# A change to a kernel

A Trainium2 kernel in raw Bass. Each change is traced through the code before it is run; then its result is given, and at the end why.

## The inputs

From the reference program:

~~~python
kernel_name = 'mk_flamingo_gated_d2_seqx_r8_8b44d5'
~~~

The reference program's inputs, by name, type and shape:

~~~text
x: float32 [8, 128, 256]
ctx_2048: float32 [8, 128, 256]
g_xattn: float32 [2]
g_ffn: float32 [2]
L0_xattn_ssm_kernel: float32 [16, 256]
L0_xattn_D: float32 [16]
L0_ffn_gate_w: float32 [32, 256]
L0_ffn_w_gate_up: float32 [32, 256, 352]
L0_ffn_w_down: float32 [32, 176, 256]
L0_ffn_ws_gate_up: float32 [256, 704]
L0_ffn_ws_down: float32 [352, 256]
L1_xattn_encoding: float32 [2, 1, 1, 256, 8]
L1_xattn_Wq: float32 [128, 128]
L1_xattn_bq: float32 [128]
L1_xattn_Wk: float32 [128, 128]
L1_xattn_bk: float32 [128]
L1_xattn_Wv: float32 [128, 128]
L1_xattn_bv: float32 [128]
L1_xattn_Wm: float32 [128, 128]
L1_xattn_bm: float32 [128]
L1_ffn_router_w: float32 [256, 8]
L1_ffn_Wa: float32 [8, 256, 128]
L1_ffn_Wb: float32 [8, 128, 256]
~~~

## The kernel

This version passes the check below. Parts that the changes do not touch are left out, as marked.

~~~python
from contextlib import ExitStack
import concourse.bass as bass
from concourse import mybir
F32 = mybir.dt.float32
BF16 = mybir.dt.bfloat16
I32 = mybir.dt.int32
ALU = mybir.AluOpType
ACT = mybir.ActivationFunctionType
AX = mybir.AxisListType.X
B, S, L = 8, 128, 256
P = 128
LB = L // P
T = B * S
NH, HD = 16, 8
PAIRS = HD * HD
E0, TOPK0, CAP, NG, TG, INTER = 32, 6, 48, 8, 3, 176
# ... lines 17 to 19 left out
SLOTC = 64
KT0 = E0 * SLOTC // P
SH = 2 * INTER
SHF = [(0, 128), (128, 128), (256, 96)]
# ... lines 24 to 30 left out
def build(nc, x, ctx_in, g_xattn, g_ffn, ssm, dskip, gate_w, wgu, wdn, wsgu, wsdn, enc,
          wq, bq, wk, bk, wv, bv, wm, bm, rw, wa, wb, out):
    es = ExitStack()
    with es:
        def sb(name, shape, dt=F32):
            return es.enter_context(nc.sbuf_tensor(name, shape, dt))
        def sem(name):
            return es.enter_context(nc.semaphore(name))
# ... lines 39 to 43 left out
        XN = sb("XN", [P, B, L])
        CTX = sb("CTX", [P, B, L])
        XNT = CTX[:, :, :].rearrange("p b l -> p (b l)").rearrange("p (k t) -> p k t", k=LB)
        R1 = sb("R1", [P, 8192])
        R2 = sb("R2", [P, 16384])
        V9 = sb("V9", [P, LB, B, NH, HD + 1])
        FQ = sb("FQ", [P, 2, L])
        SHW = sb("SHW", [P, LB, 2 * SH])
        SHD = sb("SHD", [P, 3, L])
        SA = sb("SA", [P, 3, T])
        WG = sb("WG", [P, NRING, LB, 2 * INTER])
        WD = sb("WD", [P, NRING, 2, L])
        IDF = sb("IDF", [P, P])
# ... lines 57 to 59 left out
        WST = R1[:, 0:512].rearrange("p (w n) -> p w n", w=4)
        WT = sb("WT", [P, 4, P])
        PWT = sb("PWT", [P, 2, P])
        BST = R1[0:6, 512:640]
        BT = sb("BT", [P, 6])
        BVB = sb("BVB", [P, P])
        GW = sb("GW", [E0, L])
        GT = sb("GT", [P, LB, E0])
        RW = sb("RW", [P, LB, E1])
        GR = sb("GR", [P, 4])
# ... lines 70 to 85 left out
        PS = es.enter_context(nc.psum_tensor("PS", [P, 8, 512], F32))
# ... lines 87 to 89 left out
        KT = r2(0, 2048, "p (k c) -> p k c", k=LB * B)
        QT = r2(2048, 2048, "p (k c) -> p k c", k=LB * B)
# ... lines 92 to 94 left out
        CR = r2(12288, 2048, "p (b k n) -> p b k n", b=B, k=LB)
        OL = r2(14336, 2048, "p (k c) -> p k c", k=LB * B)
        def rope_views(base):
            return dict(a=base[:, 0:512], b=base[:, 512:1024],
                        parts=base[:, 1024:1792].bitcast(BF16).rearrange("p (s n) -> p s n", s=3))
        KR = rope_views(SA[:, :, :].rearrange("p s n -> p (s n)")[:, 0:1024 + 768])
        EB = SA[:, 2, 0:512].rearrange("p (k f c) -> p k f c", k=LB, f=2)
        OH = R1[:, :].bitcast(BF16).rearrange("p (b e c) -> p b e c", b=B, e=E0)
# ... lines 103 to 106 left out
        base = [0]
# ... lines 108 to 129 left out
        SELB = sb("SELB", [P, B, E0], BF16)
        RH = sb("RH", [P, B, KT0, 8], BF16)
        IX = sb("IX", [P, KT0], I32)
        WS = sb("WS", [P, KT0])
        TH = sb("TH", [P, 2, 256])
        A1 = sb("A1", [P, 512])
# ... lines 136 to 142 stand in the diff
        KST = stacks(R1[:, 0:4096], r2(8192, 2048))
        QST = stacks(R1[:, 4096:8192], r2(10240, 2048))
        QR = rope_views(WD[:, :, :, :].rearrange("p s f n -> p (s f n)"))
# ... lines 146 to 179 left out
        ld_ctx, ld_x, ld_ssm, ld_w, ld_enc, ld_g, ld_sh = (sem(n) for n in (
            "ld_ctx", "ld_x", "ld_ssm", "ld_w", "ld_enc", "ld_g", "ld_sh"))
        ld_exp = [sem(f"ld_exp{i}") for i in range(NRING)]
        kpad_out, ld_tt, const_ok, kpad_ok = (sem(n) for n in ("kpad_out", "ld_tt", "const_ok", "kpad_ok"))
        cr_ok = sem("cr_ok")
        dve_step, act_step, pool_step = sem("dve_step"), sem("act_step"), sem("pool_step")
        job_pe, job_act = sem("job_pe"), sem("job_act")
        kv_ready, conv_done, z_done, ol_done = sem("kv_ready"), sem("conv_done"), sem("z_done"), sem("ol_done")
        kp_pe, kp_free, kp_parts, kp_out = sem("kp_pe"), sem("kp_free"), sem("kp_parts"), sem("kp_out")
        cast_in, cast_out = sem("cast_in"), sem("cast_out")
        enc_ok, f_ok = sem("enc_ok"), sem("f_ok")
        ln_var, ln_pow, ln_ok = sem("ln_var"), sem("ln_pow"), sem("ln_ok")
        ot_pe, ot_x = sem("ot_pe"), sem("ot_x")
        rows_out, zrow_out = sem("rows_out"), sem("zrow_out")
        xt_pe, xt_act = sem("xt_pe"), sem("xt_act")
        lg_pe, ss_ok, ex_ok, selb_ok, pos_pe = (sem(n) for n in ("lg_pe", "ss_ok", "ex_ok", "selb_ok", "pos_pe"))
        sh_pe, sh_th, sh_act = sem("sh_pe"), sem("sh_th"), sem("sh_act")
        oh_ok, oht_pe, oht_ok, ix_pe, ix_ok = (sem(n) for n in ("oh_ok", "oht_pe", "oht_ok", "ix_pe", "ix_ok"))
        xg_in = [sem(f"xg_in{i}") for i in range(4)]
        xb_pe, xb_act, gu_pe, th_ok, at_ok, y_pe, y_ok = (sem(n) for n in (
            "xb_pe", "xb_act", "gu_pe", "th_ok", "at_ok", "y_pe", "y_ok"))
        mo_pe, mo_x = sem("mo_pe"), sem("mo_x")
        qp_pe, qp_free, qp_parts = sem("qp_pe"), sem("qp_free"), sem("qp_parts")
        qp_out = [sem(f"qp_out{c}") for c in range(B // 2)]
        st_in = [sem(f"st_in{s}") for s in range(3)]
        kst_one = sem("kst_one")
        s_pe, s_max, ms_ok, mt_pe, mr_ok = (sem(n) for n in ("s_pe", "s_max", "ms_ok", "mt_pe", "mr_ok"))
        mrow_in, st_pe, p_ok, pv_pe = (sem(n) for n in ("mrow_in", "st_pe", "p_ok", "pv_pe"))
        on_ok, ont_pe, ot_ok, wm_pe, x3_ok = (sem(n) for n in ("on_ok", "ont_pe", "ot_ok", "wm_pe", "x3_ok"))
        ots_ok, on_pe, tmp_ok, v32_ok, nq_ok, bmg_ok = (sem(n) for n in (
            "ots_ok", "on_pe", "tmp_ok", "v32_ok", "nq_ok", "bmg_ok"))
        ld_ab, c_ok, ct_pe, ct_ok, sele_ok = (sem(n) for n in ("ld_ab", "c_ok", "ct_pe", "ct_ok", "sele_ok"))
        ss4_ok, ex4_ok = sem("ss4_ok"), sem("ex4_ok")
# ... lines 213 to 218 stand in the diff
        QBANK = (6, 4, 0, 2)
        NJ = 16
# ... lines 221 to 229 stand in the diff
            sp.wait_ge(kpad_out, 16)
            tap = bass.AP(tensor=kpad_d, offset=1, ap=[[1, P], [P + L, NH], [1, L]])
            sp.dma_start(TT, tap).then_inc(ld_tt, 16)
# ... lines 233 to 243 stand in the diff
                sp.wait_ge(y_pe, (e - NRING) // 2 + 1)
                sp.dma_start(WG[:, e % NRING, :, :], wgu[e].rearrange("(k p) f -> p k f", p=P))\
                  .then_inc(ld_exp[e % NRING], 16)
                sp.dma_start(WD[0:HI, e % NRING, :, :], wdn[e].rearrange("(k p) n -> p k n", p=HI))\
                  .then_inc(ld_exp[e % NRING], 16)
            sp.wait_ge(y_pe, KT0)
            sp.dma_start(WA, wa.rearrange("e (k p) r -> p e k r", p=P)).then_inc(ld_ab, 16)
            sp.dma_start(WB, wb.rearrange("e p n -> p e n")).then_inc(ld_ab, 16)
            def stack(b):
                if b >= 3:
                    sp.wait_ge(pv_pe, (NH // 4) * (b - 2))
                else:
                    sp.wait_ge(kst_one, b + 1)
# ... lines 257 to 262 left out
            def maxrow(b):
                sp.wait_ge(mr_ok, b + 1)
# ... lines 265 to 267 left out
            for c in range(QC):
                if c == QC - 1:
                    maxrow(0)
                sp.wait_ge(qp_parts, c + 1)
                cols = slice(c * 512, c * 512 + 512)
                sp.dma_start(qparts_d.ap().rearrange("s p n -> p s n")[:, 0:3, cols], QR["parts"]).then_inc(qp_out[c], 16)
                sp.dma_start(qparts_d.ap().rearrange("s p n -> p s n")[:, 3:5, cols], QR["parts"][:, 0:2, :])\
                  .then_inc(qp_out[c], 16)
                if c == 0:
                    sp.wait_ge(kp_out, 16 * QC)
                    sp.wait_ge(qp_out[c], 32)
                    stack(0)
                    stack(1)
            sp.wait_ge(qp_out[1], 32)
            stack(2)
            for b in range(B):
                if b + 1 < B:
                    maxrow(b + 1)
                if b + 3 < B:
                    sp.wait_ge(qp_out[(b + 3) // 2], 32)
                    stack(b + 3)
            for c in range(2):
                sp.wait_ge(o_ok, 2 * c + 2)
                sp.dma_start(out.rearrange("b s l -> s b l")[:, 4 * c:4 * c + 4, :], X[:, 4 * c:4 * c + 4, :])\
                  .then_inc(out_dma, 16)
            sp.wait_ge(out_dma, 32)
            sp.wait_ge(zrow_out, 16)
        @block.gpsimd
        def _(pool):
            n = [0]
            def done(ins):
                n[0] += 1
                ins.then_inc(pool_step, 1)
                pool.wait_ge(pool_step, n[0])
            done(pool.memset(IDF[:, :], 0.0))
            done(pool.affine_select(out=IDF[:, :], in_=IDF[:, :], compare_op=ALU.not_equal, fill=1.0,
# ... lines 304 to 312 stand in the diff
                pool.wait_ge(ln_var, rk[0])
                pool.wait_ge(const_ok, 2)
                r, v, t = RSB[:, a:z], RSA[:, a:z], RS[:, a:z]
                done(pool.tensor_tensor(r, v, MH[:, a:z], ALU.pow))
                done(pool.tensor_tensor(t, r, r, ALU.mult))
                done(pool.tensor_tensor(t, t, v, ALU.mult))
# ... lines 319 to 325 stand in the diff
                    pool.wait_ge(conv_done, h - 3)
                head = KT[:, :, h * HD:h * HD + HD]
                pool.tensor_tensor(KV[:, h % 4, :].rearrange("p (k j i) -> p k j i", j=HD, i=HD),
                                   head.unsqueeze(3).to_broadcast([P, LB * B, HD, HD]),
                                   head.unsqueeze(2).to_broadcast([P, LB * B, HD, HD]),
                                   ALU.mult).then_inc(kv_ready, 1)
                if h == 3:
                    done(pool.memset(UPB[:, :], 0.0))
                    done(pool.affine_select(out=UPB[:, :], in_=UPB[:, :], compare_op=ALU.is_ge, fill=1.0,
                                            base=0, pattern=[[-1, P]], channel_multiplier=1))
# ... lines 336 to 338 left out
                if h == 5:
# ... lines 340 to 344 left out
                    pool.affine_select(out=LTG[:, :, :], in_=LTG[:, :, :], compare_op=ALU.is_ge, fill=1.0,
                                       base=0, pattern=[[-1, NG], [1, NG]], channel_multiplier=0)\
                        .then_inc(const_ok, 1)
                if h == 7:
# ... lines 349 to 353 left out
                    for s in range(3):
                        done(pool.affine_select(out=SELE[:, :, :], in_=SELE[:, :, :], compare_op=ALU.not_equal,
                                                fill=1.0, base=-s * E1, pattern=[[-1, E1], [0, P]],
                                                channel_multiplier=1))
                    pool.memset(V9[:, :, :, :, HD:HD + 1], 1.0).then_inc(const_ok, 1)
                if h == 9:
# ... lines 360 to 366 stand in the diff
            for k in range(KT0):
                if k >= 4:
# ... lines 369 to 372 left out
            pool.wait_ge(oht_pe, KT0)
# ... lines 374 to 391 left out
            for b in range(B):
                pool.wait_ge(tmp_ok, b + 1)
                pool.tensor_tensor(X[:, b, :], X[:, b, :], TMP, ALU.add).then_inc(x3_ok, 1)
                if b + 2 < B:
                    padded(b + 2)
                root(b, b + 1)
                if b == B - 2:
                    root(0, HB)
# ... lines 400 to 407 stand in the diff
                src = v.rearrange(half, t=2, s=NH)
                dst = BST[2 * i + 1:2 * i + 2, :].rearrange("p (a t s) -> p a t s", t=2, s=NH)
                for t in range(2):
                    act.dma_start(dst[:, :, t, :], src[:, 1 - t, :].rearrange("(o a) s -> o a s", o=1))\
                       .then_inc(ld_w, 16)
            act.dma_start(BST[4:5, :], bv.rearrange("(a n) -> a n", a=1)).then_inc(ld_w, 16)
            act.dma_start(BST[5:6, :], bm.rearrange("(a n) -> a n", a=1)).then_inc(ld_w, 16)
# ... lines 415 to 441 stand in the diff
            job(BT[:, :], PS[:, 0, 0:6])
            job(GT[:, :, :].rearrange("p k e -> p (k e)"), PS[:, 1, 0:2 * E0])
            act.wait_ge(job_act, 12)
            for i, w in enumerate((0, 2)):
                src = WT[:, w, :].rearrange("p (a t s) -> p a t s", t=2, s=NH)
                dst = PWT[:, i, :].rearrange("p (a t s) -> p a t s", t=2, s=NH)
                for t in range(2):
# ... lines 449 to 470 stand in the diff
                if k >= 2:
                    act.wait_ge(gu_pe, k - 1)
                act.activation(XB[:, k % 2, :, :], PS[:, 1, 0:256], ACT.Copy).then_inc(xb_act, 1)
                act.wait_ge(oht_pe, k + 1)
                act.activation(OHT[:, k, :], PS[:, 6 + k % 2, :].bitcast(BF16), ACT.Copy).then_inc(oht_ok, 1)
                act.wait_ge(gu_pe, k + 1)
                if k >= 2:
                    act.wait_ge(at_ok, k - 1)
                act.activation(TH[0:HI, k % 2, :], PS[0:HI, 2 + k % 2, 0:256], ACT.Tanh, scale=0.5)\
                    .then_inc(th_ok, 1)
            for c in range(QC):
                casts(QR["parts"], QR["a"], QC + c, None)
            sc = 1.0 / float(HD) ** 0.5
            act.wait_ge(bmg_ok, 1)
            def exps(G):
                act.wait_ge(st_pe, G + 1)
                if G >= 4:
                    act.wait_ge(pv_pe, (G - 4) // 2 + 1)
                act.activation(PX[:, G % 4].rearrange("p h m n -> p (h m n)"),
                               PS[:, 2 * (G % 2):2 * (G % 2) + 2, :].rearrange("p a n -> p (a n)"),
                               ACT.Exp, scale=sc).then_inc(p_ok, 1)
            def heads4(Q):
# ... lines 493 to 496 left out
                act.activation(OTS[:, b % 2, q, :], PS[:, 6, 0:L], ACT.Copy).then_inc(ots_ok, 1)
            def turned(b):
# ... lines 499 to 501 left out
                act.activation(OT, PS[:, 7, 0:L], ACT.Copy).then_inc(ot_ok, 1)
# ... lines 503 to 508 left out
            def xturned(b):
                act.wait_ge(xt_pe, 4 + b + 1)
                act.activation(XNT[:, :, b * P:b * P + P], PS[:, 3 if b == B - 1 else 7, 0:L].rearrange("p (k t) -> p k t", k=LB), ACT.Copy)\
                    .then_inc(xt_act, 1)
                if b >= 1:
                    act.wait_ge(nq_ok, b)
                act.activation(SQ, XN[:, b, :], ACT.Square, accum_out=NQ[:, b:b + 1]).then_inc(nq_ok, 1)
# ... lines 516 to 530 left out
            def ctturned(c):
                act.wait_ge(ct_pe, c + 1)
                act.activation(CPT[:, c * 512:c * 512 + 512], PS[0:24, 3, :].bitcast(BF16)[:, c * 512:c * 512 + 512],
                               ACT.Copy).then_inc(ct_ok, 1)
# ... lines 535 to 540 left out
            for u in range(2 * E1):
# ... lines 542 to 544 left out
                act.activation(CB[:, u % 2, :], bank(6 + u % 2), ACT.Copy).then_inc(cb_ok, 1)
# ... lines 546 to 552 left out
        def _(pe):
            pe.wait_ge(const_ok, 1)
            jn = [0]
            def job(parts, waits=()):
                if jn[0] >= 2:
                    pe.wait_ge(job_act, jn[0] - 1)
                last = None
                for f in parts:
                    last = f(jn[0] % 2)
                last.then_inc(job_pe, 1)
                jn[0] += 1
            def turn(src, off, idn=IDF, m=P):
                w = src.shape[0]
                return lambda bk_: pe.transpose(PS[0:m, bk_, off:off + w], src, idn[0:w, 0:w])
            pe.wait_ge(cr_ok, 1)
# ... lines 568 to 583 stand in the diff
                    pe.wait_ge(ld_tt, 16)
                if h >= 2:
                    pe.wait_ge(z_done, h - 1)
                b0 = 2 + 2 * (h % 2)
                pe.matmul(PS[:, b0, :], TT[:, h, 0:P], KV[:, h % 4, 0:512], start=True, stop=True)
                pe.matmul(PS[:, b0 + 1, :], TT[:, h, P:L], KV[:, h % 4, 0:512], start=True, stop=False)
                pe.matmul(PS[:, b0 + 1, :], TT[:, h, 0:P], KV[:, h % 4, 512:1024], start=False, stop=True)\
                    .then_inc(conv_done, 1)
            def rope_mm(c, w, src, sem_pe, sem_free, b0):
# ... lines 593 to 596 left out
                pe.matmul(PS[:, b0 + 1, :], PWT[:, w // 2, :], rhs, start=True, stop=True).then_inc(sem_pe, 1)
            def vproj(g):
                lb, b0 = divmod(4 * g, B)
                fs = []
                for i in range(4):
                    fs.append(lambda bk_, i=i: pe.matmul(PS[:, bk_, i * P:i * P + P],
                                                         CTX[:, b0 + i, lb * P:lb * P + P], WT[:, 1, :],
                                                         start=True, stop=True))
# ... lines 605 to 610 stand in the diff
                    rope_mm(h // 3, 0, CTX, kp_pe, kp_free, 6)
                if h >= 1 and h % 3 == 2 and h // 3 < 4:
                    vproj(h // 3)
            pe.wait_ge(ol_done, NH)
            for g in range(4):
                pe.wait_ge(z_done, NH)
                for i in range(4):
# ... lines 618 to 649 stand in the diff
                                         SHW[:, k, half * SH + f0:half * SH + f0 + m],
                                         XNT[:, k, n2 * 512:n2 * 512 + 512], start=(k == 0), stop=(k == 1))
                last.then_inc(sh_pe, 1)
            shared(0)
            shared(1)
# ... lines 655 to 658 left out
            for k in range(1, B):
                last = pe.matmul(PS[:, 1, k * E0:256], ONB[:, :], flat[:, 0:(B - k) * E0], start=False,
                                 stop=True, skip_group_check=True)
# ... lines 662 to 672 stand in the diff
                    pe.wait_ge(oht_ok, k - 1)
                dst = PS[:, 6 + k % 2, :].bitcast(BF16)
                for b in range(B):
                    last = pe.transpose(dst[:, b * P:b * P + P],
                                        OH[:, b, 2 * k:2 * k + 2, :].rearrange("p e c -> p (e c)"), IDB[:, :])
# ... lines 678 to 710 left out
            pe.wait_ge(sh_act, 6)
# ... lines 712 to 735 left out
            pe.wait_ge(oht_ok, KT0)
            pe.wait_ge(th_ok, KT0)
            for b in range(B):
# ... lines 739 to 741 left out
                for k in range(KT0):
                    if b == 0:
                        pe.wait_ge(y_ok, k + 1)
                    for s in range(3):
                        last = pe.matmul(o, OHT[:, k, b * P:b * P + P], Y[:, k, s, :], start=False,
                                         stop=(k == KT0 - 1 and s == 2))
                    if b == B - 2 and k % 4 == 3:
                        smax(k // 4)
                    if b == B - 1 and k % 2 == 1:
                        smax(4 + k // 2)
# ... lines 752 to 758 stand in the diff
                if b >= 2:
                    pe.wait_ge(ot_ok, b - 1)
                pe.transpose(PS[0:96, 7, 0:64].bitcast(BF16), MS.rearrange("p s n -> p (s n)"), IDB[:, :])\
                    .then_inc(mt_pe, 1)
            def scores(G):
                b, g = divmod(G, UN)
# ... lines 765 to 786 left out
            def back(b, n):
# ... lines 788 to 790 left out
                elif b >= 2:
                    pe.wait_ge(xt_act, 4 + b - 1)
# ... lines 793 to 799 left out
            def outturn(b):
                pe.wait_ge(on_ok, 2 * b + 2)
                for n in range(LB):
                    last = pe.transpose(PS[:, 7, n * P:n * P + P], ON[:, n].rearrange("p d h -> p (d h)"), IDF[:, :])
                last.then_inc(ont_pe, 1)
            def project(b):
                pe.wait_ge(ot_ok, b + 1)
                if b + 2 < B:
# ... lines 808 to 814 stand in the diff
                last.then_inc(xt_pe, 1)
            q = list(range(EARLY, B * NH))
# ... lines 817 to 823 stand in the diff
            pe.wait_ge(qp_free, QC)
            for b in range(B):
                for g in range(UN):
# ... lines 827 to 846 left out
            def logits(c):
                for b in range(c * HB, c * HB + HB):
                    pe.wait_ge(xt_act, 4 + b + 1)
# ... lines 850 to 852 left out
                last.then_inc(lg_pe, 1)
            def ctturn(c):
                pe.wait_ge(c_ok, c + 1)
                if c == 1:
                    pe.wait_ge(xt_act, 4 + B)
                dst = PS[0:3 * E1, 3, :].bitcast(BF16)
# ... lines 859 to 869 left out
            def weights(u):
# ... lines 871 to 873 left out
                if u == 1:
                    pe.wait_ge(xt_act, 4 + B - 1)
# ... lines 876 to 913 left out
        def _(dve):
            n = [0]
            def done(ins):
                n[0] += 1
                ins.then_inc(dve_step, 1)
                dve.wait_ge(dve_step, n[0])
# ... lines 920 to 922 left out
            def stats(bs):
                for b in bs:
                    ins = dve.bn_stats(STT[:, b, :], X[:, b, :])
                done(ins)
                for b in bs:
                    ins = dve.bn_aggr(MV[:, b, :], STT[:, b, :])
                done(ins)
                dve.tensor_scalar(RSA[:, bs[0]:bs[-1] + 1], MV[:, bs[0]:bs[-1] + 1, 1], EPS, None, ALU.add)\
                    .then_inc(ln_var, 1)
            def apply(bs):
                lk[0] += 1
                dve.wait_ge(ln_pow, lk[0])
                for b in bs:
# ... lines 936 to 951 stand in the diff
            for k in range(LB):
                ins = dve.tensor_copy(EB[:, k].rearrange("p f (d h) -> p f d h", h=NH),
                                      bc(ENC[:, k], [P, 2, HD, NH], 3))
            ins.then_inc(enc_ok, 1)
            def two(v):
                return v.rearrange("p (b n) -> p b n", b=2)
            def rope(c, R, bias, sem_pe, sem_free, sem_parts, out_wait, cast0, b0):
                def turn_up():
                    dve.wait_ge(sem_pe, c + 1)
                    if out_wait:
                        out_wait()
                    dve.scalar_tensor_tensor(out=two(R["a"]), in0=two(PS[:, b0, :]), scalar=BT[:, bias:bias + 1],
                                             in1=bc(FQ[:, 0, :], [P, 2, L], 1), op0=ALU.add, op1=ALU.mult)
                    dve.scalar_tensor_tensor(out=two(R["b"]), in0=two(PS[:, b0 + 1, :]),
                                             scalar=BT[:, bias + 1:bias + 2],
                                             in1=bc(FQ[:, 1, :], [P, 2, L], 1), op0=ALU.add, op1=ALU.mult)\
                        .then_inc(sem_free, 1)
                def add_up():
                    dve.wait_ge(sem_free, c + 1)
                    dve.tensor_tensor(R["a"], R["a"], R["b"], ALU.add).then_inc(cast_in, 1)
                def rest():
                    dve.wait_ge(cast_out, 2 * cast0 + 1)
                    dve.tensor_tensor(R["a"], R["a"], R["parts"][:, 0, :], ALU.subtract).then_inc(cast_in, 1)
                def last():
                    dve.wait_ge(cast_out, 2 * cast0 + 2)
                    dve.tensor_tensor(R["parts"][:, 2, :], R["a"], R["parts"][:, 1, :], ALU.subtract)\
                        .then_inc(sem_parts, 1)
                return [turn_up, add_up, rest, last]
            def krope(c):
                if c == 0:
                    dve.wait_ge(job_act, 12)
# ... lines 983 to 989 stand in the diff
                dve.wait_ge(job_pe, 12 + g + 1)
                src = PS[:, g % 2, :].rearrange("p (b c) -> p b c", b=4)
                for i in range(4):
                    ins = dve.tensor_tensor(V9[:, lb, b0 + i, :, 0:HD].rearrange("p h d -> p d h"),
                                            src[:, i, :].rearrange("p (d h) -> p d h", h=NH),
                                            BVB[:, :].rearrange("p (d h) -> p d h", h=NH), ALU.add)
                ins.then_inc(job_act, 1)
            def zmul(h):
                dve.wait_ge(conv_done, h + 1)
                b0 = 2 + 2 * (h % 2)
# ... lines 1000 to 1004 left out
                dve.tensor_reduce(OL[:, :, h * HD:h * HD + HD], zz, AX, ALU.add).then_inc(ol_done, 1)
            dve.wait_ge(job_act, 8)
# ... lines 1007 to 1012 left out
            dve.wait_ge(act_step, 1)
            for g in range(4):
                dve.wait_ge(ot_pe, g + 1)
                v = X[:, 2 * g:2 * g + 2, :].rearrange("p b l -> p (b l)")
# ... lines 1017 to 1024 stand in the diff
            done(dve.tensor_reduce(GS, LG.rearrange("p b (g k) -> p b g k", g=NG), AX, ALU.max))
            sh4 = [P, B, NG, NG]
            dve.tensor_tensor(C1, bc(GS, sh4, 2), bc(GS, sh4, 3), ALU.is_gt)
            done(dve.tensor_tensor(C2, bc(GS, sh4, 2), bc(GS, sh4, 3), ALU.is_equal))
            done(dve.tensor_tensor(C2, C2, bc(LTG[:, :, :], sh4, 1), ALU.mult))
# ... lines 1030 to 1039 left out
            dve.tensor_tensor(SS, SC, bc(M8[:, :, 0], sh3, 2), ALU.subtract).then_inc(ss_ok, 1)
# ... lines 1041 to 1048 left out
            done(dve.tensor_tensor(EQ, EQ, PF, ALU.mult))
            done(dve.tensor_tensor(SEL, GTR, EQ, ALU.add))
            dve.tensor_copy(SELB[:, :, :], SEL).then_inc(selb_ok, 1)
            dve.wait_ge(ex_ok, 1)
# ... lines 1053 to 1071 stand in the diff
                                          in1=SEL.rearrange(fl), op0=ALU.is_lt, op1=ALU.mult))
            done(dve.scalar_tensor_tensor(out=PK[:, :, :].rearrange(fl), in0=PS[:, 1, 0:256], scalar=float(SLOTC),
                                          in1=VL.rearrange(fl), op0=ALU.subtract, op1=ALU.mult))
            done(dve.tensor_scalar(PK[:, :, :], PK[:, :, :], float(SLOTC), None, ALU.add))
# ... lines 1076 to 1081 left out
            done(dve.tensor_tensor(w4, w4, rh(0), ALU.subtract))
            done(dve.tensor_copy(rh(1), w4))
            done(dve.tensor_tensor(rh(2), w4, rh(1), ALU.subtract))
            dve.wait_ge(const_ok, 11)
# ... lines 1086 to 1093 stand in the diff
            dve.tensor_tensor(IX[:, :], WS[:, :], ixv[:, :, 1], ALU.add).then_inc(ix_ok, 1)
            dve.wait_ge(ix_ok, 1)
            for eo in range(2):
# ... lines 1097 to 1099 left out
            def silu(k):
# ... lines 1101 to 1107 left out
                dve.scalar_tensor_tensor(out=AT[:, k % 2].rearrange("p f e c -> p (f e c)"), in0=A1[0:HI, 0:256],
                                         scalar=0.5, in1=PS[0:HI, 2 + k % 2, 256:512], op0=ALU.mult,
                                         op1=ALU.mult).then_inc(at_ok, 1)
            def yout(k):
# ... lines 1112 to 1119 left out
                dve.tensor_tensor(Y[:, k, 2, :], YR[:, :], Y[:, k, 1, :], ALU.subtract).then_inc(y_ok, 1)
# ... lines 1121 to 1131 left out
            dve.tensor_scalar(BMG[:, :], BT[:, 5:6], TGT[:, 1:2], None, ALU.mult).then_inc(bmg_ok, 1)
# ... lines 1133 to 1136 left out
            for g in range(QC):
# ... lines 1138 to 1142 left out
                dve.scalar_tensor_tensor(out=v, in0=PS[:, g, :], scalar=TGT[:, 2:3], in1=v,
                                         op0=ALU.mult, op1=ALU.add).then_inc(mo_x, 1)
# ... lines 1145 to 1150 left out
            def maxparts(b):
# ... lines 1152 to 1161 left out
                dve.tensor_tensor(MS[:, 2, :], MXR, MS[:, 1, :], ALU.subtract).then_inc(ms_ok, 1)
# ... lines 1163 to 1167 left out
            def normal(b, m):
# ... lines 1169 to 1173 left out
                dve.tensor_tensor(ON[:, m], o[:, :, 0:HD].rearrange("p h d -> p d h"),
                                  bc(RO[:, m, :], [P, HD, NH], 1), ALU.mult).then_inc(on_ok, 1)
# ... lines 1176 to 1203 left out
            def asknorm(c):
                dve.wait_ge(nq_ok, HB * (c + 1))
                dve.tensor_scalar(RSA[:, c * HB:c * HB + HB], NQ[:, c * HB:c * HB + HB], 1e-24, None, ALU.max)\
                    .then_inc(ln_var, 1)
            def route(c):
# ... lines 1209 to 1212 left out
                def first():
                    lk[0] += 1
                    dve.wait_ge(ln_pow, lk[0])
                    dve.wait_ge(lg_pe, 2 + c)
# ... lines 1217 to 1223 left out
                    dve.tensor_tensor(lg, lg, bc(m8[:, :, 0], s8, 2), ALU.subtract).then_inc(ss4_ok, 1)
# ... lines 1225 to 1232 left out
                def third():
# ... lines 1234 to 1241 left out
                    dve.tensor_tensor(cp[:, :, 2, :], ex, cp[:, :, 1, :], ALU.subtract).then_inc(c_ok, 1)
# ... lines 1243 to 1256 left out
            for u in range(2 * E1):
# ... lines 1258 to 1268 left out
                if u % E1 == E1 - 1:
                    c = u // E1
                    dve.wait_ge(o_pe, E1 * (c + 1))
                    for g in range(2):
                        v = X[:, 4 * c + 2 * g:4 * c + 2 * g + 2, :].rearrange("p b l -> p (b l)")
                        dve.scalar_tensor_tensor(out=v, in0=PS[:, 2 * c + g, :], scalar=TGT[:, 3:4], in1=v,
                                                 op0=ALU.mult, op1=ALU.add).then_inc(o_ok, 1)
# ... lines 1276 to 1297 left out
~~~

## The check

Each version is built for the chip and then run in the instruction-level simulator with its race detector on. The run must end, and the outputs must be finite and agree with the reference within bounds. A version can fail by a data race, a semaphore race, a deadlock, NaN or inf, wrong values, a read of memory that it has not written, or a refusal by the build. The simulator fills memory that was never written with NaN and refuses most reads of bytes that still belong to an earlier tile.

## Change 1, to the kernel above

~~~diff
--- before.py
+++ after.py
@@ -136,7 +136,8 @@
         AT = sb("AT", [HI, 2, 2, 2, SLOTC])
         YR = sb("YR", [P, L])
         THS = R2[:, 8192:8192 + 1024].rearrange("p (s n) -> p s n", s=2)
-        A1S = R2[:, 9216:9216 + 512]
+        SGT = R2[:, 9216:9216 + 1024].rearrange("p (s n) -> p s n", s=2)
+        SUP = R2[:, 10240:10240 + 1024].rearrange("p (s n) -> p s n", s=2)
         def stacks(r1, r2_):
             return [r1.bitcast(BF16)[:, i * 4096:i * 4096 + 4096].rearrange("p (h n) -> p h n", h=NH)
                     for i in range(2)] + [r2_.bitcast(BF16).rearrange("p (h n) -> p h n", h=NH)]
@@ -213,6 +214,7 @@
         cb_pe, cb_ok, a_pe, ae_ok, o_pe, o_ok, out_dma = (sem(n) for n in (
             "cb_pe", "cb_ok", "a_pe", "ae_ok", "o_pe", "o_ok", "out_dma"))
         HB = B // 2
+        LN2, LN3, LN4 = 2, 2 + B // 2, 2 + B
         QC = B // 2
         EARLY = 12
         QLATE = 16
@@ -221,9 +223,9 @@
         block = es.enter_context(nc.Block())
         @block.sync
         def _(sp):
-            sp.dma_start(CTX[:, :, :], ctx_in.rearrange("b s l -> s b l")).then_inc(ld_ctx, 16)
             sp.dma_start(KPAD[:, P:P + L], ssm).then_inc(ld_ssm, 16)
             sp.dma_start(DSK[:, :], dskip.rearrange("(h a) -> h a", a=1)).then_inc(ld_ssm, 16)
+            sp.dma_start(CTX[:, :, :], ctx_in.rearrange("b s l -> s b l")).then_inc(ld_ctx, 16)
             sp.dma_start(X[:, :, :], x.rearrange("b s l -> s b l")).then_inc(ld_x, 16)
             sp.wait_ge(kpad_ok, 1)
             sp.dma_start(kpad_d.ap(), KPAD).then_inc(kpad_out, 16)
@@ -233,11 +235,14 @@
             for e in range(NRING):
                 sp.dma_start(WG[:, e, :, :], wgu[e].rearrange("(k p) f -> p k f", p=P)).then_inc(ld_exp[e], 16)
                 sp.dma_start(WD[0:HI, e, :, :], wdn[e].rearrange("(k p) n -> p k n", p=HI)).then_inc(ld_exp[e], 16)
+            sp.dma_start(SHW[:, :, :], wsgu.rearrange("(k p) f -> p k f", p=P)).then_inc(ld_sh, 16)
+            sp.dma_start(SHD[:, 0:2, :], wsdn[0:256, :].rearrange("(k p) n -> p k n", p=P)).then_inc(ld_sh, 16)
+            sp.dma_start(SHD[0:96, 2, :], wsdn[256:352, :]).then_inc(ld_sh, 16)
             for c in range(QC):
                 sp.wait_ge(kp_parts, c + 1)
                 sp.dma_start(kparts_d.ap().rearrange("s p n -> p s n")[:, :, c * 512:c * 512 + 512],
                              KR["parts"]).then_inc(kp_out, 16)
-            sp.wait_ge(ln_ok, 2)
+            sp.wait_ge(ln_ok, LN3)
             sp.dma_start(rows_d.ap()[1:T + 1, :].rearrange("(b s) l -> s b l", b=B), XN[:, :, :])\
               .then_inc(rows_out, 16)
             for e in range(NRING, E0):
@@ -304,9 +309,6 @@
                                     base=0, pattern=[[-1, P]], channel_multiplier=1))
             pool.tensor_copy(IDB[:, :], IDF[:, :]).then_inc(const_ok, 1)
             pool.memset(MH[:, :], -0.5).then_inc(const_ok, 1)
-            pool.dma_start(SHW[:, :, :], wsgu.rearrange("(k p) f -> p k f", p=P)).then_inc(ld_sh, 16)
-            pool.dma_start(SHD[:, 0:2, :], wsdn[0:256, :].rearrange("(k p) n -> p k n", p=P)).then_inc(ld_sh, 16)
-            pool.dma_start(SHD[0:96, 2, :], wsdn[256:352, :]).then_inc(ld_sh, 16)
             rk = [0]
             def root(a, z):
                 rk[0] += 1
@@ -319,7 +321,13 @@
                 done(pool.tensor_scalar(t, t, -0.5, 1.5, ALU.mult, ALU.add))
                 pool.tensor_tensor(t, t, r, ALU.mult).then_inc(ln_pow, 1)
                 pool.wait_ge(ln_pow, rk[0])
-            root(0, B)
+            root(0, HB)
+            root(HB, B)
+            def kpart(c, s):
+                pool.wait_ge(cast_out, 2 * c + s + 1)
+                dst = KR["a"] if s == 0 else KR["parts"][:, 2, :]
+                pool.tensor_tensor(dst, KR["a"], KR["parts"][:, s, :], ALU.subtract)\
+                    .then_inc(cast_in if s == 0 else kp_parts, 1)
             pool.wait_ge(job_act, 4)
             for h in range(NH):
                 if h >= 4:
@@ -360,7 +368,23 @@
                     pool.memset(OH[:, :, :, CAP:SLOTC], 0.0).then_inc(const_ok, 1)
                     done(pool.memset(ZROW[:, :], 0.0))
                     pool.dma_start(rows_d.ap()[0:1, :], ZROW[:, :]).then_inc(zrow_out, 16)
-            root(0, B)
+                if h >= 5 and h % 3 == 2:
+                    kpart(h // 3 - 1, 0)
+                if h >= 6 and h % 3 == 0:
+                    kpart(h // 3 - 2, 1)
+            kpart(QC - 1, 0)
+            kpart(QC - 1, 1)
+            for c in range(QC):
+                root(2 * c, 2 * c + 2)
+            pool.wait_ge(kp_out, 16 * QC)
+            for u in range(6):
+                n2, f = divmod(u, 3)
+                m = SHF[f][1]
+                pool.wait_ge(sh_th, u + 1)
+                done(pool.tensor_tensor(SGT[0:m, u % 2, :], SGT[0:m, u % 2, :], THS[0:m, u % 2, :], ALU.mult))
+                pool.tensor_tensor(SA[0:m, f, n2 * 512:n2 * 512 + 512], SGT[0:m, u % 2, :], SUP[0:m, u % 2, :],
+                                   ALU.mult).then_inc(sh_act, 1)
+                pool.wait_ge(sh_act, u + 1)
             pool.wait_ge(ix_ok, 1)
             pool.wait_ge(rows_out, 16)
             pool.wait_ge(zrow_out, 16)
@@ -400,8 +424,23 @@
             root(HB, B)
         @block.scalar
         def _(act):
+            act.dma_start(GR[:, 0:2], g_xattn.partition_broadcast(P)).then_inc(ld_g, 16)
+            act.dma_start(GR[:, 2:4], g_ffn.partition_broadcast(P)).then_inc(ld_g, 16)
             for i, w in enumerate((wk, wv, wq, wm)):
                 act.dma_start(WST[:, i, :], w).then_inc(ld_w, 16)
+            jn = [0]
+            def job(dst, src):
+                act.wait_ge(job_pe, jn[0] + 1)
+                act.activation(dst, src, ACT.Copy).then_inc(job_act, 1)
+                jn[0] += 1
+            def bank(i, w=512):
+                return PS[:, i, 0:w]
+            def casts(parts, a, k, sem_in):
+                for s in range(2):
+                    act.wait_ge(cast_in, 2 * k + s + 1)
+                    act.activation(parts[:, s, :], a, ACT.Copy).then_inc(cast_out, 1)
+            for g in range(4):
+                job(KT[:, 4 * g:4 * g + 4, :].rearrange("p k c -> p (k c)"), bank(g % 2))
             half = "(a t s) -> a t s"
             for i, v in enumerate((bk, bq)):
                 act.dma_start(BST[2 * i:2 * i + 1, :], v.rearrange("(a n) -> a n", a=1)).then_inc(ld_w, 16)
@@ -415,27 +454,12 @@
             act.dma_start(BVB[:, :], bv.partition_broadcast(P)).then_inc(ld_w, 16)
             act.dma_start(GW[:, :], gate_w).then_inc(ld_w, 16)
             act.dma_start(RW[:, :, :], rw.rearrange("(k p) e -> p k e", p=P)).then_inc(ld_w, 16)
-            act.dma_start(GR[:, 0:2], g_xattn.partition_broadcast(P)).then_inc(ld_g, 16)
-            act.dma_start(GR[:, 2:4], g_ffn.partition_broadcast(P)).then_inc(ld_g, 16)
             for f in range(2):
                 act.dma_start(ENC[:, :, f, :], enc[f, 0, 0].rearrange("(k p) d -> p k d", p=P)).then_inc(ld_enc, 16)
             act.wait_ge(ld_g, 32)
             act.activation(TGT[:, :], GR[:, :], ACT.Tanh).then_inc(act_step, 1)
-            jn = [0]
-            def job(dst, src):
-                act.wait_ge(job_pe, jn[0] + 1)
-                act.activation(dst, src, ACT.Copy).then_inc(job_act, 1)
-                jn[0] += 1
-            def bank(i, w=512):
-                return PS[:, i, 0:w]
-            def casts(parts, a, k, sem_in):
-                for s in range(2):
-                    act.wait_ge(cast_in, 2 * k + s + 1)
-                    act.activation(parts[:, s, :], a, ACT.Copy).then_inc(cast_out, 1)
-            for g in range(4):
-                job(KT[:, 4 * g:4 * g + 4, :].rearrange("p k c -> p (k c)"), bank(g % 2))
-            for g in range(4):
-                job(QT[:, 4 * g:4 * g + 4, :].rearrange("p k c -> p (k c)"), bank(g % 2))
+            for i, g in enumerate((0, 2, 1, 3)):
+                job(QT[:, 4 * g:4 * g + 4, :].rearrange("p k c -> p (k c)"), bank(i % 2))
             job(WT[:, :, :].rearrange("p k c -> p (k c)"), bank(0))
             job(FQ[:, :, :].rearrange("p f (k n) -> p k f n", k=LB),
                 PS[:, 1, :].rearrange("p (k f n) -> p k f n", k=LB, f=2))
@@ -449,22 +473,26 @@
                     act.activation(dst[:, :, t, :], src[:, :, 1 - t, :], ACT.Copy).then_inc(f_ok, 1)
             for c in range(QC):
                 casts(KR["parts"], KR["a"], c, None)
-            def turn_in(base):
-                for g in range(4):
-                    act.wait_ge(xt_pe, base + g + 1)
-                    act.activation(XNT[:, g // 2, (g % 2) * 512:(g % 2) * 512 + 512], bank(6 + g % 2), ACT.Copy)\
-                        .then_inc(xt_act, 1)
-            turn_in(0)
+            for c in range(QC):
+                act.wait_ge(xt_pe, c + 1)
+                act.activation(XNT[:, :, c * 256:c * 256 + 256], bank(6 + c % 2).rearrange("p (k n) -> p k n", k=LB),
+                               ACT.Copy).then_inc(xt_act, 1)
             def shared(u):
                 act.wait_ge(sh_pe, u + 1)
                 if u >= 2:
                     act.wait_ge(sh_act, u - 1)
                 m = SHF[u % 3][1]
-                act.activation(THS[0:m, u % 2, :], PS[0:m, 2 + 2 * (u % 2), :], ACT.Tanh, scale=0.5)\
-                    .then_inc(sh_th, 1)
+                b0 = 2 + 2 * (u % 2)
+                act.activation(THS[0:m, u % 2, :], PS[0:m, b0, :], ACT.Tanh, scale=0.5).then_inc(act_step, 1)
+                act.activation(SGT[0:m, u % 2, :], PS[0:m, b0, :], ACT.Copy, scale=0.5)
+                act.activation(SUP[0:m, u % 2, :], PS[0:m, b0 + 1, :], ACT.Copy)
+                act.wait_ge(act_step, u + 2)
+                act.activation(THS[0:m, u % 2, :], THS[0:m, u % 2, :], ACT.Copy, bias=1.0).then_inc(sh_th, 1)
+            shared(0)
+            shared(1)
             act.wait_ge(ss_ok, 1)
             act.activation(EX, SS, ACT.Exp).then_inc(ex_ok, 1)
-            for u in range(6):
+            for u in range(2, 6):
                 shared(u)
             for k in range(KT0):
                 act.wait_ge(xb_pe, k + 1)
@@ -568,16 +596,17 @@
             for g in range(4):
                 lb, b0 = divmod(4 * g, B)
                 job([turn(CR[:, b0 + i, lb, :], i * P) for i in range(4)])
-            pe.wait_ge(ln_ok, 1)
-            for g in range(4):
+            for g in (0, 2, 1, 3):
                 lb, b0 = divmod(4 * g, B)
+                pe.wait_ge(ln_ok, 1 + b0 // HB)
                 job([turn(XN[:, b0 + i, lb * P:lb * P + P], i * P) for i in range(4)])
-            pe.wait_ge(ld_w, 16 * 15)
-            job([turn(WST[:, i, :], i * P) for i in range(4)])
-            pe.wait_ge(enc_ok, 1)
-            job([turn(EB[:, k, f, :], (k * 2 + f) * P) for k in range(LB) for f in range(2)])
-            job([turn(BST, 0)])
-            job([turn(GW[:, k * P:k * P + P], k * E0) for k in range(LB)])
+            def tables():
+                pe.wait_ge(ld_w, 16 * 15)
+                job([turn(WST[:, i, :], i * P) for i in range(4)])
+                pe.wait_ge(enc_ok, 1)
+                job([turn(EB[:, k, f, :], (k * 2 + f) * P) for k in range(LB) for f in range(2)])
+                job([turn(BST, 0)])
+                job([turn(GW[:, k * P:k * P + P], k * E0) for k in range(LB)])
             def conv(h):
                 pe.wait_ge(kv_ready, h + 1)
                 if h == 0:
@@ -605,6 +634,8 @@
                 job(fs)
             for h in range(NH):
                 conv(h)
+                if h == 0:
+                    tables()
                 if h == 1:
                     pe.wait_ge(f_ok, 4)
                 if 1 <= h and h % 3 == 1 and h // 3 < QC:
@@ -618,32 +649,35 @@
                     b, lb = 2 * g + i // 2, i % 2
                     last = pe.transpose(PS[:, 2 + g, i * P:i * P + P], OL[:, lb * B + b, :], IDF[:, :])
                 last.then_inc(ot_pe, 1)
-            def turn_in(base, wait_free):
-                for g in range(4):
-                    if g >= 2:
-                        pe.wait_ge(xt_act, base + g - 1)
-                    for i in range(4):
-                        t = (g % 2) * 4 + i
-                        last = pe.transpose(PS[:, 6 + g % 2, i * P:i * P + P],
-                                            XN[:, t, (g // 2) * P:(g // 2) * P + P], IDF[:, :])
-                    last.then_inc(xt_pe, 1)
-            pe.wait_ge(ln_ok, 2)
+            def logits0(c):
+                for b in (2 * c, 2 * c + 1):
+                    for k in range(LB):
+                        last = pe.matmul(PS[:, 0, b * E0:b * E0 + E0], XNT[:, k, b * P:b * P + P], GT[:, k, :],
+                                         start=(k == 0), stop=(k == 1))
+                return last
             pe.wait_ge(kp_free, QC)
-            turn_in(0, None)
-            pe.wait_ge(xt_act, 4)
             pe.wait_ge(job_act, NJ)
-            for b in range(B):
+            for c in range(QC):
+                pe.wait_ge(ln_ok, LN2 + c + 1)
+                if c >= 2:
+                    pe.wait_ge(xt_act, c - 1)
                 for k in range(LB):
-                    last = pe.matmul(PS[:, 0, b * E0:b * E0 + E0], XNT[:, k, b * P:b * P + P], GT[:, k, :],
-                                     start=(k == 0), stop=(k == 1))
-            last.then_inc(lg_pe, 1)
+                    for i in range(2):
+                        last = pe.transpose(PS[:, 6 + c % 2, (2 * k + i) * P:(2 * k + i + 1) * P],
+                                            XN[:, 2 * c + i, k * P:k * P + P], IDF[:, :])
+                last.then_inc(xt_pe, 1)
+                if c >= 1:
+                    pe.wait_ge(xt_act, c)
+                    logits0(c - 1)
+            pe.wait_ge(xt_act, QC)
+            logits0(QC - 1).then_inc(lg_pe, 1)
             pe.wait_ge(ld_sh, 48)
             pe.wait_ge(ot_x, 4)
             def shared(u):
                 n2, f = divmod(u, 3)
                 f0, m = SHF[f]
                 if u >= 2:
-                    pe.wait_ge(sh_act, u - 1)
+                    pe.wait_ge(sh_th, u - 1)
                 for half in range(2):
                     for k in range(LB):
                         last = pe.matmul(PS[0:m, 2 + 2 * (u % 2) + half, :],
@@ -662,11 +696,12 @@
             last.then_inc(pos_pe, 1)
             for u in range(2, 6):
                 shared(u)
-            pe.wait_ge(oh_ok, B)
-            for k in range(KT0):
-                for b in range(B):
-                    last = pe.matmul(PS[:, 0, k * 8:k * 8 + 8], OH[:, b, 2 * k:2 * k + 2, :].rearrange("p e c -> p (e c)"),
-                                     RH[:, b, k, :], start=(b == 0), stop=(b == B - 1))
+                for b in (2 * u - 4, 2 * u - 3):
+                    pe.wait_ge(oh_ok, b + 1)
+                    for k in range(KT0):
+                        last = pe.matmul(PS[:, 0, k * 8:k * 8 + 8],
+                                         OH[:, b, 2 * k:2 * k + 2, :].rearrange("p e c -> p (e c)"),
+                                         RH[:, b, k, :], start=(b == 0 and k == 0), stop=True, skip_group_check=True)
             last.then_inc(ix_pe, 1)
             def oh_turn(k):
                 if k >= 2:
@@ -752,7 +787,7 @@
                 if b % 2 == 1:
                     last.then_inc(mo_pe, 1)
                     if b >= 3:
-                        pe.wait_ge(ln_ok, 2 + b // 2)
+                        pe.wait_ge(ln_ok, LN3 + b // 2)
                         rope_mm(b // 2 - 1, 2, XN, qp_pe, None, QBANK[b // 2 - 1])
             def maxturn(b):
                 pe.wait_ge(ms_ok, b + 1)
@@ -808,7 +843,7 @@
                     pe.wait_ge(mr_ok, b + 3)
                 pe.matmul(PS[:, 7, 256:512], WT[:, 3, :], OT, start=True, stop=True).then_inc(wm_pe, 1)
             def xturn(b):
-                pe.wait_ge(ln_ok, 3 + QC + b)
+                pe.wait_ge(ln_ok, LN4 + b + 1)
                 pe.wait_ge(tmp_ok, min(b + 2, B))
                 for k in range(LB):
                     last = pe.transpose(PS[:, 3 if b == B - 1 else 7, k * P:k * P + P], XN[:, b, k * P:k * P + P], IDF[:, :])
@@ -817,7 +852,7 @@
             for _ in range(2 * LEAD - EARLY):
                 smax(q.pop(0))
                 if q[0] == QLATE:
-                    pe.wait_ge(ln_ok, 2 + QC)
+                    pe.wait_ge(ln_ok, LN4)
                     rope_mm(QC - 1, 2, XN, qp_pe, None, QBANK[QC - 1])
                 if q[0] == NH:
                     maxturn(0)
@@ -936,16 +971,16 @@
                     ins = dve.tensor_scalar(XN[:, b, :], X[:, b, :], MV[:, b, 0:1], RS[:, b:b + 1],
                                             ALU.subtract, ALU.mult)
                 ins.then_inc(ln_ok, 1)
-            def layernorm(bs=range(B)):
-                stats(bs)
-                apply(bs)
-            dve.wait_ge(ld_ctx, 16)
-            dve.tensor_copy(CR, CTX[:, :, :].rearrange("p b (k n) -> p b k n", k=LB)[:, :, :, ::-1]).then_inc(cr_ok, 1)
             done(dve.memset(KPAD[:, 0:P], 0.0))
             dve.wait_ge(ld_ssm, 32)
             dve.tensor_tensor(KPAD[:, P:P + 1], KPAD[:, P:P + 1], DSK[:, :], ALU.add).then_inc(kpad_ok, 1)
+            dve.wait_ge(ld_ctx, 16)
+            dve.tensor_copy(CR, CTX[:, :, :].rearrange("p b (k n) -> p b k n", k=LB)[:, :, :, ::-1]).then_inc(cr_ok, 1)
             dve.wait_ge(ld_x, 16)
-            layernorm()
+            stats(range(HB))
+            stats(range(HB, B))
+            apply(range(HB))
+            apply(range(HB, B))
             dve.wait_ge(ld_enc, 32)
             even = ENC[:, :, 1, :].rearrange("p k (a t) -> p k a t", t=2)[:, :, :, 0]
             done(dve.tensor_scalar(even, even, -1.0, None, ALU.mult))
@@ -983,7 +1018,7 @@
                 def w():
                     if c >= 1:
                         dve.wait_ge(kp_out, 16 * c)
-                for step in rope(c, KR, 0, kp_pe, kp_free, kp_parts, w, c, 6):
+                for step in rope(c, KR, 0, kp_pe, kp_free, kp_parts, w, c, 6)[0:2]:
                     step()
             def vout(g):
                 lb, b0 = divmod(4 * g, B)
@@ -1017,8 +1052,11 @@
                 ins = dve.scalar_tensor_tensor(out=v, in0=PS[:, 2 + g, :], scalar=TGT[:, 0:1], in1=v,
                                                op0=ALU.mult, op1=ALU.add)
                 ins.then_inc(ot_x, 1)
-            dve.wait_ge(ot_x, 4)
-            layernorm()
+                dve.wait_ge(ot_x, g + 1)
+                stats(range(2 * g, 2 * g + 2))
+                if g >= 1:
+                    apply(range(2 * g - 2, 2 * g))
+            apply(range(B - 2, B))
             dve.wait_ge(lg_pe, 1)
             dve.wait_ge(const_ok, 10)
             done(dve.tensor_copy(LG.rearrange("p b e -> p (b e)"), PS[:, 0, 0:256]))
@@ -1053,19 +1091,6 @@
             done(dve.tensor_reduce(SE, EX, AX, ALU.add))
             done(dve.reciprocal(SE, SE))
             done(dve.tensor_tensor(EX, EX, bc(SE, sh3, 2), ALU.mult))
-            def shared(u):
-                n2, f = divmod(u, 3)
-                m = SHF[f][1]
-                b0 = 2 + 2 * (u % 2)
-                dve.wait_ge(sh_th, u + 1)
-                if u >= 1:
-                    dve.wait_ge(sh_act, u)
-                done(dve.scalar_tensor_tensor(out=A1S[0:m, :], in0=THS[0:m, u % 2, :], scalar=1.0,
-                                              in1=PS[0:m, b0, :], op0=ALU.add, op1=ALU.mult))
-                dve.scalar_tensor_tensor(out=SA[0:m, f, n2 * 512:n2 * 512 + 512], in0=A1S[0:m, :], scalar=0.5,
-                                         in1=PS[0:m, b0 + 1, :], op0=ALU.mult, op1=ALU.mult).then_inc(sh_act, 1)
-            dve.wait_ge(kp_out, 16 * QC)
-            shared(0)
             dve.wait_ge(pos_pe, 1)
             pos = PS[:, 1, 0:256].rearrange("p (b e) -> p b e", b=B)
             done(dve.scalar_tensor_tensor(out=VL.rearrange(fl), in0=PS[:, 1, 0:256], scalar=float(CAP),
@@ -1086,8 +1111,6 @@
             for b in range(B):
                 dve.tensor_tensor(OH[:, b, :, 0:CAP], bc(PK[:, b, :], [P, E0, CAP], 2),
                                   bc(IOT[:, :], [P, E0, CAP], 1), ALU.is_equal).then_inc(oh_ok, 1)
-                if b < 5:
-                    shared(b + 1)
             dve.wait_ge(ix_pe, 1)
             ixv = PS[:, 0, 0:KT0 * 8].rearrange("p (k c) -> p k c", c=8)
             done(dve.tensor_copy(WS[:, :], ixv[:, :, 0]))
~~~

### Trace

1. The diff, hunk by hunk.
- A1S goes; SGT (R2 9216..10240) and SUP (10240..11264) appear.
- LN2=2, LN3=6, LN4=10 with B=8.
- SP loads KPAD before CTX; the SHW/SHD loads move from Pool to SP; the rows_d store waits ln_ok 6.
- Pool: root in two halves, new `kpart`, calls to it in the head loop and after it, four pair roots, the shared-expert products.
- ACT: GR loads first, KT jobs before later loads, QT jobs in order 0,2,1,3, pair turns of XNT, a longer `shared`.
- PE: turns reordered, `tables()` after conv(0), per-pair turns and logits0, shared waits sh_th, OH products interleaved.
- DVE: KPAD first, split layernorms, krope cut to two steps, its `shared` removed.

2. LN counts. The first norm applies twice (ln_ok 1, 2). The second applies four pairs (3..6 = LN3). The PE wait `LN2 + c + 1` for c=0 is 3, for c=3 is 6. The third norm's waits go from `2 + b // 2` to `LN3 + b // 2`, and `3 + QC + b` (7+b) becomes `LN4 + b + 1` (11+b). The shift is +4 everywhere, matching one extra apply in the first norm and three in the second.

3. First-norm XN turns. g in (0,2,1,3) gives b0 = 0,0,4,4, waits ln_ok 1,1,2,2. ACT writes QT in the same order with `bank(i % 2)`, and the PE job parity also alternates. The pairing holds.

4. Does `tables()` after conv(0) block anything? It uses jobs 8..11 on banks 0/1, conv(0) banks 2/3. ACT reaches WT, FQ, BT and GT in that order after the eight KT/QT jobs. The loads counted in ld_w are issued after the KT jobs, which depend only on CR turns. No cycle shows.

5. ACT `shared(u)`. act_step stands at 1 after TGT; the THS Tanh makes it u+2, and `act.wait_ge(act_step, u + 2)` precedes the in-place +1. Slot reuse: u>=2 waits sh_act u-1, after the Pool products of u-2. PE bank reuse waits sh_th u-1, raised by the last ACT instruction after both PSUM copies. Those copies are on ACT's strict FIFO queue, ahead of the incrementing one. Pool reads only SBUF here, as it must: the Trainium skill's page on PSUM says GpSimd cannot touch it. What else lives at R2 9728..11264 during routing stands in left-out lines.

6. The arithmetic of shared: (tanh+1) × 0.5·gate × up equals the removed DVE form. SA is written after `pool.wait_ge(kp_out, 16 * QC)`, which replaces DVE's removed wait of the same value.

7. OH products: b runs 0..7 over u=2..5, start only at b=0,k=0. The PSUM page of the Trainium skill says such a start clears the bits of the whole bank on the quadrants written; later columns therefore overwrite first and accumulate next. Bank 0's logits were copied to LG by DVE before OH was made.

8. krope and kpart. DVE does turn_up and add_up (cast_in 2c+1). ACT casts parts 0 (cast_out 2c+1). kpart(c,0): a -= parts0, cast_in 2c+2. ACT casts parts 1 (cast_out 2c+2). kpart(c,1): parts2 = a - parts1, kp_parts c+1. For one call each per chunk this is sound: the wait on cast_out 2c+2 also orders Pool's own read of `a` behind its write. The next turn_up waits kp_out 16·(c+1).

9. Is each kpart called once? The loop is `for h in range(NH)` with NH=16.
- `if h >= 5 and h % 3 == 2: kpart(h // 3 - 1, 0)`: h=5→c0, 8→c1, 11→c2, 14→c3.
- `if h >= 6 and h % 3 == 0: kpart(h // 3 - 2, 1)`: h=6→c0, 9→c1, 12→c2, 15→c3.
QC is 4, so all four chunks are finished inside the loop. Then follow `kpart(QC - 1, 0)` and `kpart(QC - 1, 1)`, which are c=3 again. Chunk 3 is treated twice.

10. Could the first calls for c=3 stall instead? PE's rope_mm runs at h=1,4,7,10, so chunk 3 is issued after conv(10). Pool at h=14 has delivered kv_ready 15, ahead of that need, and chunk 2's parts were finished at h=12. So cast_out 7 and 8 arrive, and kp_parts reaches 4 at h=15.

11. The repeat, with values. kpart(3,0) waits cast_out 7, already met: it rewrites `a` and raises cast_in from 8 to 9. kpart(3,1) waits cast_out 8, already met by the first round: it reads `a` with no wait on the write just issued, and writes KR["parts"][:, 2, :] again, kp_parts 5.
Meanwhile SP passes `sp.wait_ge(kp_parts, c + 1)` at 4 and starts the kparts_d store, which reads all three parts. Nothing makes Pool's second write wait for that store; kp_out 64 is awaited on Pool only later, after the four roots. So a DMA read and a Pool write of the same SBUF bytes are unordered.

12. Later effects. The residual would have parts0 taken off twice, giving wrong K for chunk 3 if the store sees it. The surplus cast_in 9 also meets ACT's wait for the first QR cast (2·4+1 = 9) before DVE has written QR["a"], another unordered read. Both come after step 11.

13. Weighing. The doubled kpart(3,·) is fixed by the unrolled loop, not by timing. Its first consequences are the unordered `a` read on Pool and the parts2 write against the SP store; early cast and wrong values follow. A hang is not indicated, since surplus increments only release waits. The forecast is a data race.

Verdict before the run: it fails with a data race (chance of passing: 4 in 100).

### Result

The version failed with a data race.

~~~text
RaceCondition: Single-core race (core 0)
READ(SA) without proper synchronization with prior op WRITE(SA) which is Pool instruction #64, but this READ is only synchronized with Pool instructions through #61.
Prior Instruction I-400 :  PL TensorTensor wait:S[cast_out]>=7 out=[dt.float32@SA_set:[[3072, 128], [1, 512]]] in=[dt.float32@SA_set:[[3072, 128], [1, 512]], dt.bfloat16@SA_set+2048:[[6144, 128], [1, 512]]] op=AluOpType.subtract  update:S[cast_in]++1
Current Instruction I-402 :  PL TensorTensor wait:S[cast_out]>=8 out=[dt.bfloat16@SA_set+3072:[[6144, 128], [1, 512]]] in=[dt.float32@SA_set:[[3072, 128], [1, 512]], dt.bfloat16@SA_set+2560:[[6144, 128], [1, 512]]] op=AluOpType.subtract  update:S[kp_parts]++1
~~~

## Trying a fix

Steps 9 and 11 found it: Pool instruction #64 (I-400, cast_out>=7) is the repeated kpart(3, 0), and I-402 (cast_out>=8) the repeated kpart(3, 1); #61 is the first kpart(3, 0). Each chunk needs one call of each kind, so the tail calls go.

~~~diff
--- before.py
+++ after.py
@@ -373,6 +373,4 @@
                 if h >= 6 and h % 3 == 0:
                     kpart(h // 3 - 2, 1)
-            kpart(QC - 1, 0)
-            kpart(QC - 1, 1)
             for c in range(QC):
                 root(2 * c, 2 * c + 2)
~~~

With the tail gone, cast_in stands at 8 and kp_parts at 4 after the loop, as ACT and SP expect, and every read of KR["a"] on Pool follows a cast that waited for its write. The loop already ran to its end, so the deletion adds no stall. The remaining risk is a hidden fault behind it, chiefly SGT and SUP over R2 ranges whose other users stand in left-out lines. A pass is likely. Chance of passing: 86 in 100.

The patched version passed the check.

The pass confirms that the two tail calls were the fault and that nothing else in the change trips the check; the patched version was not run on a chip. The patch cures the fault: the loop alone handles each of the four chunks once, and no order is added and no overlap given up. The forecast's risk over SGT and SUP rested on left-out lines, and the pass shows no clash there. No other printed place repeats the slip.

## Why change 1 failed

The rule comes from the message: a read needs a wait or an explicit drain that covers the prior write, even on Pool's own queue. A count that the first round has already reached vouches for that round's write only.

Before the change DVE ran `rest` and `last` inside `rope`, once per chunk, and the wait for `cast_out` 2c+2 covered the write of that same round.

On a chip, both instructions of the pair take the same partitions, and the Trainium skill's GPSIMD page warns only of partitions that a different core wrote, so harm from the pair alone is open. The code settles harm by another route: the surplus `cast_in` increment lets ACT's QR casts pass their waits one increment early, so they may read QR["a"] before DVE writes it.

The trace in hindsight. The forecast before the first run was right. Step 9 decided it by unrolling the loop, and step 11 named the reported pair.

Step 4 is false in "The loads counted in ld_w are issued after the KT jobs": the four WST loads also increment `ld_w` and stand before them. Its conclusion is unaffected.

Step 11's second conflict, the repeat's write of parts 2 against the SP store, and step 12's early QR cast follow from the code, but the message reports neither. The patched version has neither, since the repeat is gone. Step 5 left the other users of R2 to left-out lines; the pass gives no sign of a clash there.

To carry over. When a software-pipelined step moves into a loop with calls left after it as a tail, unroll the loop's conditions to the last trip and check that each chunk is handled once. A repeated call finds its semaphore wait already met by the first round and so orders nothing that the repeat itself adds.
